# A change to a kernel

A Trainium2 kernel in Tile for eight cores. Each change is traced through the code before it is run; then its result is given, and at the end why.

## The inputs

From the reference program:

~~~python
kernel_name = 'mk_decoder_postln_d1_seqx_r8_2f1f39'
~~~

The reference program's inputs, by name, type and shape, before any split over the cores:

~~~text
x: bfloat16 [16, 64, 512]
ctx_4096: bfloat16 [16, 64, 512]
L0_attn_w_gate: bfloat16 [1376, 512]
L0_attn_w_up: bfloat16 [1376, 512]
L0_attn_w_down: bfloat16 [512, 1376]
L0_xattn_Wq: bfloat16 [512, 512]
L0_xattn_bq: bfloat16 [512]
L0_xattn_Wk: bfloat16 [512, 512]
L0_xattn_bk: bfloat16 [512]
L0_xattn_Wv: bfloat16 [512, 512]
L0_xattn_bv: bfloat16 [512]
L0_xattn_interference: bfloat16 [16, 4, 4]
L0_xattn_amp: bfloat16 [1]
L0_xattn_Wo: bfloat16 [512, 512]
L0_xattn_bo: bfloat16 [512]
L0_ffn_W_base: bfloat16 [512, 512]
L0_ffn_b_base: bfloat16 [512]
L0_ffn_W_router: bfloat16 [8, 512]
L0_ffn_lora_A: bfloat16 [8, 16, 512]
L0_ffn_lora_B: bfloat16 [8, 512, 16]
~~~

## The kernel

This version passes the check below. Lines that stand in the diff are not repeated here, as marked.

~~~python
from concourse import mybir
Alu = mybir.AluOpType
Act = mybir.ActivationFunctionType
AX = mybir.AxisListType
bf = mybir.dt.bfloat16
# ... lines 6 to 15 stand in the diff
    return {"x": (CORES, None, None), "ctx_4096": (CORES, None, None)}
def kernel(tc, ins, outs):
    with (
        tc.sbuf_pool(name="sb", bufs=1) as sb,
        tc.psum_pool(name="ps", bufs=1) as ps,
        tc.manual_schedule(),
    ):
        body(tc, tc.nc, ins, outs, sb, ps)
def body(tc, nc, ins, outs, sb, ps):
    V, S, P, T = nc.vector, nc.scalar, nc.gpsimd, nc.tensor
    x = ins["x"].rearrange("b s h -> (b s) h")
# ... lines 27 to 33 stand in the diff
        return ps.tile([128, 1024], bf, name=name, tag=tag, bufs=BUFS[tag])
    def t_load(name, src, shape, q=None):
        t = sb.tile(shape, bf, name=name)
        (q or nc.sync).dma_start(out=t[:], in_=src, transpose=True)
        return t
    def const(name, shape, dtype, value, eng=None):
        t = sb.tile(shape, dtype, name=name)
        (eng or V).memset(t[:], value)
        return t
    def keep_warm(tile, n, rhs=None, lhs=None):
        lhs = ones[:, 0:128] if lhs is None else lhs
        for _ in range(n):
            T.matmul(tile[:], lhs, ones[:] if rhs is None else rhs, start=True, stop=True, skip_group_check=True)
    def transpose4(src, tp, chunks=(0, 1, 2, 3)):
# ... lines 48 to 61 stand in the diff
    ones = const("ones", [128, 512], bf, 1.0)
    S.activation(scr[:, 0:1], scr[:, 1:2], Act.Silu)
    bias = const("bias", [128, 4, 512], bf, 0.0)
    rk = const("rk", [128, 512], bf, 0.0)
    cn = sb.tile([128, 512], bf, name="cn")
# ... lines 67 to 78 stand in the diff
    lb = sb.tile([128, 4, 8, 16], bf, name="lb")
    for c in range(4):
        nc.sync.dma_start(out=lb[:, c], in_=ins[F + "lora_B"][:, 128 * c:128 * (c + 1), :].rearrange("e p r -> p e r"))
    ident = const("ident", [128, 128], bf, 0.0, P)
    P.affine_select(ident[:], ident[:], pattern=[[-1, 128]], compare_op=Alu.not_equal, fill=1.0, base=0, channel_multiplier=1)
    P.dma_start(out=cn[:], in_=ctx)
    selh = const("selh", [16, 512], bf, 0.0, P)
    P.affine_select(
        selh[:].rearrange("p (c d) -> p c d", c=16), selh[:].rearrange("p (c d) -> p c d", c=16),
        pattern=[[-1, 16], [0, 32]], compare_op=Alu.not_equal, fill=1.0, base=0, channel_multiplier=1)
    sel = const("sel", [64, 512], bf, 0.0, P)
    P.affine_select(
        sel[:].rearrange("p (c d i) -> p c d i", c=16, d=8), sel[:].rearrange("p (c d i) -> p c d i", c=16, d=8),
        pattern=[[-4, 16], [0, 8], [-1, 4]], compare_op=Alu.not_equal, fill=1.0, base=0, channel_multiplier=1)
    mhalf = const("mhalf", [128, 1], f32, -0.5, P)
    for i, n in enumerate(("bk", "bq", "bv", "bo")):
        P.dma_start(out=bias[0:1, i, :], in_=ins[X + n][:].unsqueeze(0))
    P.dma_start(out=rk[0:1, :], in_=ins[F + "b_base"][:].unsqueeze(0))
    P.dma_start(out=wr[:], in_=ins[F + "W_router"][:, :])
    mask4 = sb.tile([128, 4], f32, name="mask4")
    V.tensor_reduce(mask4[:], ident[:].rearrange("p (g j) -> p j g", j=4), axis=AX.X, op=Alu.add)
    bdm = sb.tile([128, 32], f32, name="bdm")
# ... lines 101 to 113 stand in the diff
    transpose4(xn, xtp)
    xT = sb.tile([128, 4, 128], bf, name="xT")
    V.tensor_copy(xT[:].rearrange("p c t -> p (c t)"), xtp[:, 0:512])
    keep_warm(y1, 3)
    s16 = sb.tile([128, I], f16, name="s16")
    ab = sb.tile([128, I], f16, name="ab")
    cmp = sb.tile([128, I], f16, name="cmp")
    ones16 = const("ones16", [128, 128], f16, 1.0)
    junk = sb.tile([128, 512], f16, name="junk")
    sums = sb.tile([128, 1], f32, name="sums")
    def gate(i):
        a, b = blocks[i]
        hp = bank("sc", f"h{i}")
        for k in range(4):
            T.matmul(hp[:, 0:b - a], xT[:, k, :], wgT[i][:, k, :], start=(k == 0), stop=(k == 3))
        S.activation(s16[:, a:b], hp[:, 0:b - a], Act.Silu)
    def keys(i):
        a, b = blocks[i]
        V.tensor_scalar(ab[:, a:b].bitcast(u16), s16[:, a:b].bitcast(u16), 0x7FFF, None, op0=Alu.bitwise_and)
    n_sc = [0]
    def sc1(name):
        n_sc[0] += 1
        return sb.tile([128, 1], f32, name=f"{name}{n_sc[0]}")
    cmps = []
    def step(t, n, kt):
        c = sc1("c")
        cm = sb.tile([128, I], f16, name=f"cmp{n_sc[0]}")
        V.tensor_scalar(cm[:, 0:n], ab[:, 0:n], t[:], -float(n // 2), op0=Alu.is_gt, op1=Alu.add, accum_out=c[:])
        t2 = sc1("t")
        V.scalar_tensor_tensor(t2[:], c[:], kt, t[:], op0=Alu.mult, op1=Alu.add)
        cmps.append(cm)
        return t2
    su = sb.tile([128, I], bf, name="su")
    ub = sb.tile([128, I], bf, name="ub")
    def up(i):
        a, b = blocks[i]
        u = bank("sc", f"u{i}")
        for k in range(4):
            rhs = wuA[:, k, a:b] if i < 2 else wuB[:, k, :]
            T.matmul(u[:, 0:b - a], xT[:, k, :], rhs, start=(k == 0), stop=(k == 3))
# ... lines 154 to 160 stand in the diff
        T.matmul(apr[:, 4 * c:4 * c + 4], sel[:, 128 * c:128 * (c + 1)], inter[:], start=True, stop=True)
    T.matmul(apr[:, 16:17], ones[0:1, 0:128], amp[:], start=True, stop=True)
    keep_warm(y1, 2)
    S.activation(junk[:], s16[:, 0:512], Act.Abs, accum_out=sums[:])
    asb = sb.tile([128, 1], f32, name="asb")
    V.tensor_scalar(asb[:], apr[:, 16:17], 0.1, None, op0=Alu.mult)
    rv = sb.tile([128, 4, 4], f32, name="rv")
    V.scalar_tensor_tensor(rv[:], apr[:, 0:16].rearrange("p (c m) -> p c m", c=4), asb[:],
                           mask4[:].unsqueeze(1).to_broadcast([128, 4, 4]), op0=Alu.mult, op1=Alu.add)
    ra = sb.tile([128, 4, 4, 4], f32, name="ra")
    V.scalar_tensor_tensor(ra[:], apr[:, 32:96].rearrange("p (c j m) -> p c j m", c=4, j=4), asb[:],
                           eye4[:].unsqueeze(1).to_broadcast([128, 4, 4, 4]), op0=Alu.mult, op1=Alu.add)
    tt = sb.tile([128, 4, 4, 4], bf, name="tt")
    for m in range(4):
        V.tensor_tensor(tt[:, m], ra[:, :, :, m], rv[:, :, m].unsqueeze(2).to_broadcast([128, 4, 4]), op=Alu.mult)
    sm = sb.tile([128, 4, 4, 128], bf, name="sm")
    for m in range(4):
        P.tensor_tensor(sm[:, m].rearrange("p c (g j) -> p c g j", j=4),
                        bdmx[:].unsqueeze(1).to_broadcast([128, 4, 32, 4]),
                        tt[:, m].unsqueeze(2).to_broadcast([128, 4, 32, 4]), op=Alu.mult)
    keys(0)
    t = sc1("t")
    V.tensor_scalar(t[:], sums[:], 0.75 / 512, None, op0=Alu.mult)
    kt0 = sb.tile([128, 2], f32, name="kt0")
    V.tensor_scalar(kt0[:, 0:1], sums[:], 0.75 / 512 / 220.0, None, op0=Alu.mult)
    V.tensor_scalar(kt0[:, 1:2], sums[:], 0.75 / 512 / 440.0, None, op0=Alu.mult)
    t = step(t, 512, kt0[:, 0:1])
    t = step(t, 512, kt0[:, 0:1])
    gate(1)
    keys(1)
    keep_warm(y1, 2)
    t = step(t, 1024, kt0[:, 1:2])
    kt4 = sb.tile([128, 5], f32, name="kt4")
    V.tensor_scalar(kt4[:], gains[:], t[:], None, op0=Alu.mult)
    gate(2)
    keys(2)
    keep_warm(y1, 3)
    g = sb.tile([128, IP], bf, name="g")
    V.memset(g[:, 1280:1312], 0.0)
    R = sb.tile([128, 4, 128], bf, name="R")
    P.tensor_tensor(R[:].rearrange("p c (g j) -> p c g j", j=4), bdmx[:].unsqueeze(1).to_broadcast([128, 4, 32, 4]),
                    rv[:].unsqueeze(2).to_broadcast([128, 4, 32, 4]), op=Alu.mult)
    ctp = bank16("tp", "ctp")
    transpose4(cn, ctp)
    ctxT = sb.tile([128, 4, 128], bf, name="ctxT")
    S.copy(ctxT[:].rearrange("p c t -> p (c t)"), ctp[:, 0:512])
    wrTp = bank16("tp", "wrTp")
    for c in range(4):
        T.transpose(wrTp[:, 8 * c:8 * c + 8], wr[:, 128 * c:128 * (c + 1)], ident[0:8, 0:8])
    wrT = sb.tile([128, 4, 8], bf, name="wrT")
    S.copy(wrT[:].rearrange("p c e -> p (c e)"), wrTp[:, 0:32])
    t = step(t, I, kt4[:, 0:1])
    t = step(t, I, kt4[:, 1:2])
    up(0)
    up(1)
    keep_warm(y1, 2)
    t = step(t, I, kt4[:, 2:3])
    up(2)
    keep_warm(y1, 3, cmps[-1][:, 0:512], ones16[:])
# ... lines 220 to 240 stand in the diff
        P.memset(vbd[b][64:128, :, :, 1, 8:9], 1.0)
# ... lines 242 to 274 stand in the diff
        V.bn_stats(st[:, 1], yb[:, 0:256])
        mv = sb.tile([128, 2], f32, name=f"mv{name}")
        V.bn_aggr(mv[:], st[:])
        ve = sb.tile([128, 1], f32, name=f"ve{name}")
        if eps is None:
            V.tensor_scalar(ve[:], mv[:, 1:2], EPS, None, op0=Alu.add)
        else:
            V.tensor_tensor(ve[:], mv[:, 1:2], eps[:], op=Alu.add)
        rs = sb.tile([128, 1], f32, name=f"rs{name}")
        P.tensor_tensor(rs[:], ve[:], mhalf[:], op=Alu.pow)
        return mv, ve, rs
    def apply(ya, yb, mv, rs, name):
        nb = sb.tile([128, 1], f32, name=f"nb{name}")
        P.tensor_scalar(nb[:], mv[:, 0:1], rs[:], -1.0, op0=Alu.mult, op1=Alu.mult)
        da, db = (sb.tile([128, 256], bf, name=f"x{name}{h}") for h in "ab")
        V.tensor_scalar(da[:], ya[:, 0:256], mv[:, 0:1], rs[:], op0=Alu.subtract, op1=Alu.mult)
        S.activation(db[:], yb[:, 0:256], Act.Identity, bias=nb[:], scale=rs[:])
        return da, db
    def transpose_evac(da, db, pa, pb, name):
        res = []
        for d, p, h in ((da, pa, "a"), (db, pb, "b")):
            for c in range(2):
                T.transpose(p[:, 128 * c:128 * (c + 1)], d[:, 128 * c:128 * (c + 1)], ident[:])
            t_ = sb.tile([128, 2, 128], bf, name=f"{name}{h}")
            o, i_ = t_[:].rearrange("p c t -> p (c t)"), p[:, 0:256]
# ... lines 300 to 518 stand in the diff
    o3 = out.rearrange("(r p) f -> p r f", p=128)
    with tc.collective(replica_groups=[list(range(8))], shared_outs=[ea[:], eb[:]], sems=2) as cc:
        ra_, rb_ = cc.sems
        cc.remote_dma_broadcast_einops(ea[:], x3a[:], remote_sem=ra_, repeat="R p f -> S p R f")
        cc.remote_dma_broadcast_einops(eb[:], x3b[:], remote_sem=rb_, repeat="R p f -> S p R f")
        cc.wait_inc(ra_, 16, acquire=[ea[:]])
        cc.wait_inc(rb_, 16, acquire=[eb[:]])
    nc.sync.dma_start(out=o3[:, :, 0:256], in_=ea[:])
    nc.scalar.dma_start(out=o3[:, :, 256:512], in_=eb[:])
~~~

## The check

Each version is built for the chip and then run in the instruction-level simulator with its race detector on. The run must end, and the outputs must be finite and agree with the reference within bounds. A version can fail by a data race, a semaphore race, a deadlock, NaN or inf, wrong values, a read of memory that it has not written, or a refusal by the build. The simulator fills memory that was never written with NaN and refuses most reads of bytes that still belong to an earlier tile. Tile gives a tile its slot at its first write; tiles of one tag take their slots in the order in which the code first writes them, while other ready work may be reordered; a deadlock over slots is found when the kernel is built. The race detector takes semaphore waits and drains, with what follows from them, as order. Queue order serves between TensorE's matmuls and transposes, except in the row-tile case below; on another engine it does not order a compute instruction's write after an earlier compute instruction's read, whatever the distance. It also counts as data races, when nothing orders them, two engines on one PSUM bank and 32-partition quadrant, reads included; two matmuls from different row tiles of one tiling mode into one bank and quadrant; and two Pool instructions in which different Q7 cores both read or both write the same 16 partitions, the cores being counted from each operand's start partition. A wait on an engine's compute instruction covers its earlier compute instructions. Most reads of SBUF or PSUM bytes last written under another tensor's name are refused, padding included.

## Change 1, to the kernel above

~~~diff
--- before.py
+++ after.py
@@ -6,10 +6,14 @@
 f16 = mybir.dt.float16
 f32 = mybir.dt.float32
 u16 = mybir.dt.uint16
+i32 = mybir.dt.int32
+E = mybir.EngineType
 CORES = ("core_a", "core_b", "hbm")
 I = 1376
 IP = 1408
 EPS = 1e-5
+MISS = 4
+FLAG = 127.5
 X = "L0_xattn_"
 F = "L0_ffn_"
 def input_shard_spec():
@@ -27,7 +31,7 @@
     ctx = ins["ctx_4096"].rearrange("b s h -> (b s) h")
     wg, wu, wd = ins["L0_attn_w_gate"], ins["L0_attn_w_up"], ins["L0_attn_w_down"]
     out = outs[0].rearrange("b s h -> (b s) h")
-    BUFS = dict(sc=3, uu=3, mm=1, tp=1)
+    BUFS = dict(sc=3, uu=2, yy=2, tp=1)
     def bank(tag, name):
         return ps.tile([128, 512], f32, name=name, tag=tag, bufs=BUFS[tag])
     def bank16(tag, name):
@@ -48,14 +52,13 @@
         for c in chunks:
             T.transpose(tp[:, 128 * c:128 * (c + 1)], src[:, 128 * c:128 * (c + 1)], ident[:])
     blocks = ((0, 512), (512, 1024), (1024, I))
-    wgT = [t_load("wgT0", wg[0:512, :], [128, 4, 512], S)]
+    inter = sb.tile([64, 4], bf, name="inter")
+    nc.sync.dma_start(out=inter[:], in_=ins[X + "interference"].rearrange("h i j -> (h i) j"))
+    wgT = [t_load(f"wgT{i}", wg[a:b, :], [128, 4, b - a]) for i, (a, b) in enumerate(blocks)]
     xn = sb.tile([128, 512], bf, name="xn")
-    nc.sync.dma_start(out=xn[:], in_=x)
-    wgT += [t_load(f"wgT{i}", wg[a:b, :], [128, 4, b - a]) for i, (a, b) in list(enumerate(blocks))[1:]]
-    inter = sb.tile([64, 4], bf, name="inter")
-    P.dma_start(out=inter[:], in_=ins[X + "interference"].rearrange("h i j -> (h i) j"))
+    S.dma_start(out=xn[:], in_=x)
     inter16 = sb.tile([16, 16], bf, name="inter16")
-    P.dma_start(out=inter16[:], in_=ins[X + "interference"].rearrange("h i j -> h (i j)"))
+    S.dma_start(out=inter16[:], in_=ins[X + "interference"].rearrange("h i j -> h (i j)"))
     amp = sb.tile([1, 1], bf, name="amp")
     P.dma_start(out=amp[:], in_=ins[X + "amp"][:].unsqueeze(0))
     scr = const("scr", [128, 8], f32, 0.0)
@@ -67,12 +70,12 @@
     wr = sb.tile([8, 512], bf, name="wr")
     wuA = t_load("wuA", wu[0:1024, :], [128, 4, 1024])
     wuB = t_load("wuB", wu[1024:I, :], [128, 4, I - 1024])
-    wkT = t_load("wkT", ins[X + "Wk"][:, :], [128, 4, 512])
     wdT = sb.tile([128, 11, 512], bf, name="wdT")
     nc.sync.dma_start(out=wdT[:, 0:10, :], in_=wd[:, 0:1280], transpose=True)
     nc.sync.dma_start(out=wdT[:, 10, :], in_=wd[:, I - 128:I], transpose=True)
+    wkT = t_load("wkT", ins[X + "Wk"][:, :], [128, 4, 512])
+    wvT = t_load("wvT", ins[X + "Wv"][:, :], [128, 4, 512])
     wqT = t_load("wqT", ins[X + "Wq"][:, :], [128, 4, 512])
-    wvT = t_load("wvT", ins[X + "Wv"][:, :], [128, 4, 512])
     woT = t_load("woT", ins[X + "Wo"][:, :], [128, 4, 512])
     wbT = t_load("wbT", ins[F + "W_base"][:, :], [128, 4, 512])
     aT = t_load("aT", ins[F + "lora_A"].rearrange("e r d -> (e r) d"), [128, 4, 128])
@@ -101,13 +104,15 @@
     V.tensor_reduce(bdm[:], ident[:].rearrange("p (g j) -> p g j", j=4), axis=AX.X, op=Alu.add)
     bdmx = sb.tile([128, 32, 4], bf, name="bdmx")
     V.tensor_copy(bdmx[:], bdm[:].unsqueeze(2).to_broadcast([128, 32, 4]))
+    bdr = sb.tile([128, 4], f32, name="bdr")
+    V.tensor_reduce(bdr[:], ident[:].rearrange("p (r j) -> p r j", r=4), axis=AX.X, op=Alu.add)
     eye4 = const("eye4", [128, 4, 4], f32, 0.0)
     for j in range(4):
         V.memset(eye4[:, j, j:j + 1], 1.0)
     gains = sb.tile([128, 5], f32, name="gains")
     for i, gain in enumerate((1.0, 0.75, 0.6, 0.5, 0.4)):
         V.memset(gains[:, i:i + 1], gain / 590.0)
-    ya1, yb1 = bank("uu", "ya1"), bank("uu", "yb1")
+    ya1, yb1 = bank("yy", "ya1"), bank("yy", "yb1")
     y1 = ya1
     keep_warm(y1, 4)
     xtp = bank16("tp", "xtp")
@@ -154,7 +159,7 @@
         S.copy(ub[:, a:b], u[:, 0:b - a])
         P.tensor_tensor(su[:, a:b], s16[:, a:b], ub[:, a:b], op=Alu.mult)
     gate(0)
-    apr = bank("mm", "apr")
+    apr = bank("uu", "apr")
     for c in range(4):
         T.matmul(apr[:, 32 + 16 * c:48 + 16 * c], selh[:, 128 * c:128 * (c + 1)], inter16[:], start=True, stop=True)
     for c in range(4):
@@ -220,21 +225,7 @@
     t = step(t, I, kt4[:, 3:4])
     keep_warm(y1, 2, cmps[-1][:, 0:512], ones16[:])
     t = step(t, I, kt4[:, 4:5])
-    kp = bank("mm", "kp")
-    for c in range(4):
-        T.matmul(kp[:, 128 * c:128 * (c + 1)], bias[:, 0, 128 * c:128 * (c + 1)], ones[:, 0:128], start=True, stop=False)
-        for k in range(4):
-            T.matmul(kp[:, 128 * c:128 * (c + 1)], wkT[:, k, 128 * c:128 * (c + 1)], ctxT[:, k, :], start=False, stop=(k == 3))
-    kpre = sb.tile([128, 4, 128], bf, name="kpre")
-    S.copy(kpre[:].rearrange("p c k -> p (c k)"), kp[:])
-    k4 = [sb.tile([128, 2, 4, 64], bf, name=f"k4{c}") for c in range(4)]
-    def k4_chunk(c):
-        tile = bank("sc", f"k4p{c}")
-        for m in range(4):
-            T.matmul(tile[:, 128 * m:128 * (m + 1)], sm[:, m, c, :], kpre[:, c, :], start=True, stop=True)
-        S.copy(k4[c][:].rearrange("p b m k -> p m b k"), tile[:].rearrange("p (m b k) -> p m b k", m=4, b=2))
-    k4_chunk(0)
-    k4_chunk(1)
+    su_ok = sb.tile([128, 1], f32, name="su_ok")
     vbd = [const(f"vbd{b}", [128, 16, 2, 2, 9], bf, 0.0, P) for b in range(2)]
     for b in range(2):
         P.memset(vbd[b][0:64, :, :, 0, 8:9], 1.0)
@@ -242,33 +233,55 @@
     msm = const("msm", [128, 128], bf, 0.0, P)
     mss = const("mss", [128, 128], bf, 0.0, P)
     rw = const("rw", [128, 512], bf, 0.0, P)
-    sel2 = const("sel2", [128, 8, 2, 64], bf, 0.0, P)
-    P.affine_select(
-        sel2[:].rearrange("p n j k -> p (n j) k"), sel2[:].rearrange("p n j k -> p (n j) k"),
-        pattern=[[-1, 16], [0, 64]], compare_op=Alu.not_equal, fill=1.0, base=0, channel_multiplier=1)
-    mxq = [const(f"mxq{c}", [128, 128], bf, 0.0, P) for c in range(4)]
-    for a, b, o in ((0, 512, 0), (512, 1024, 512), (1024, 1280, 1024), (1280, I, 1312)):
-        V.tensor_scalar(cmp[:, a:b], ab[:, a:b], t[:], None, op0=Alu.is_gt)
-        V.tensor_tensor(g[:, o:o + b - a], cmp[:, a:b], su[:, a:b], op=Alu.mult)
-    gT = [sb.tile([128, 4, 128], bf, name=f"gT{q}") for q in range(3)]
-    for q in range(3):
-        lo, hi = 4 * q, min(4 * q + 4, 11)
-        tp = bank16("sc", f"gtp{q}")
-        for c in range(lo, hi):
-            T.transpose(tp[:, 128 * (c - lo):128 * (c - lo + 1)], g[:, 128 * c:128 * (c + 1)], ident[:])
-        S.copy(gT[q][:, 0:hi - lo, :].rearrange("p c t -> p (c t)"), tp[:, 0:128 * (hi - lo)])
-    k4_chunk(2)
-    k4_chunk(3)
-    S.activation(scr[:, 2:3], scr[:, 1:2], Act.Exp)
-    halves = ((ya1, slice(0, 256)), (yb1, slice(256, 512)))
-    for y, cols in halves:
-        T.matmul(y[:, 0:256], ident[:], xn[:, cols], start=True, stop=False, skip_group_check=True)
-    for y, cols in halves:
-        for c in range(8):
-            T.matmul(y[:, 0:256], gT[c // 4][:, c % 4, :], wdT[:, c, cols], start=False, stop=False, skip_group_check=True)
-    for y, cols in halves:
-        for c in range(8, 11):
-            T.matmul(y[:, 0:256], gT[c // 4][:, c % 4, :], wdT[:, c, cols], start=False, stop=(c == 10), skip_group_check=True)
+    k4 = [sb.tile([128, 2, 4, 64], bf, name=f"k4{c}") for c in range(4)]
+    kpre = sb.tile([128, 4, 128], bf, name="kpre")
+    vT = sb.tile([128, 4, 2, 64], bf, name="vT")
+    def ctx_proj(i, w, dst, name):
+        tile = bank("uu", name)
+        for c in range(4):
+            T.matmul(tile[:, 128 * c:128 * (c + 1)], bias[:, i, 128 * c:128 * (c + 1)], ones[:, 0:128], start=True, stop=False)
+            for k in range(4):
+                T.matmul(tile[:, 128 * c:128 * (c + 1)], w[:, k, 128 * c:128 * (c + 1)], ctxT[:, k, :], start=False, stop=(k == 3))
+        S.copy(dst, tile[:])
+    def k4_chunk(c):
+        tile = bank("sc", f"k4p{c}")
+        for m in range(4):
+            T.matmul(tile[:, 128 * m:128 * (m + 1)], sm[:, m, c, :], kpre[:, c, :], start=True, stop=True)
+        S.copy(k4[c][:].rearrange("p b m k -> p m b k"), tile[:].rearrange("p (m b k) -> p m b k", m=4, b=2))
+    def v_mix(b):
+        tile = bank("uu", f"vp{b}")
+        for c in range(4):
+            for j in range(2):
+                T.matmul(tile[64 * j:64 * j + 64, 128 * c:128 * (c + 1)], vT[:, c, b, :], R[:, c, :], start=True, stop=True)
+        for j in range(2):
+            pj = slice(64 * j, 64 * (j + 1))
+            src = tile[pj, :].rearrange("p (h d n j) -> p h n j d", h=16, d=8, n=2, j=2)[:, :, :, j, :]
+            S.copy(vbd[b][pj, :, :, j, 0:8], src)
+    halves = (slice(0, 256), slice(256, 512))
+    def down(tg, key, op, t, ya, yb):
+        for y, cols in zip((ya, yb), halves):
+            T.matmul(y[:, 0:256], ident[:], xn[:, cols], start=True, stop=False, skip_group_check=True)
+        for a, b, o in ((0, 512, 0), (512, 1024, 512), (1024, 1280, 1024), (1280, I, 1312)):
+            V.scalar_tensor_tensor(g[:, o:o + b - a], key[:, a:b], t[:], su[:, a:b], op0=op, op1=Alu.mult)
+        gT = [sb.tile([128, 4, 128], bf, name=f"gT{q}{tg}") for q in range(3)]
+        def g_trans(q):
+            lo, hi = 4 * q, min(4 * q + 4, 11)
+            tp = bank16("sc", f"gtp{q}{tg}")
+            for c in range(lo, hi):
+                T.transpose(tp[:, 128 * (c - lo):128 * (c - lo + 1)], g[:, 128 * c:128 * (c + 1)], ident[:])
+            S.copy(gT[q][:, 0:hi - lo, :].rearrange("p c t -> p (c t)"), tp[:, 0:128 * (hi - lo)])
+        def part(lo, hi, y, cols):
+            for c in range(lo, hi):
+                T.matmul(y[:, 0:256], gT[c // 4][:, c % 4, :], wdT[:, c, cols], start=False, stop=(c == 10), skip_group_check=True)
+        g_trans(0)
+        g_trans(1)
+        part(0, 4, ya, halves[0])
+        part(0, 4, yb, halves[1])
+        g_trans(2)
+        part(4, 8, ya, halves[0])
+        part(4, 8, yb, halves[1])
+        part(8, 11, ya, halves[0])
+        part(8, 11, yb, halves[1])
     def stats(ya, yb, name, eps):
         st = sb.tile([128, 2, 6], f32, name=f"st{name}")
         V.bn_stats(st[:, 0], ya[:, 0:256])
@@ -300,219 +313,269 @@
             V.tensor_copy(o, i_) if h == "a" else S.copy(o, i_)
             res += [t_[:, 0, :], t_[:, 1, :]]
         return res
-    mv1, ve1, rs1 = stats(ya1, yb1, "1", None)
-    x1a, x1b = apply(ya1, yb1, mv1, rs1, "1")
-    x1T = transpose_evac(x1a, x1b, bank16("tp", "x1pa"), bank16("mm", "x1pb"), "x1T")
-    qT = {}
-    def q_pair(h, on_act):
-        qp = bank("uu", f"qp{h}")
+    def q_proj(h, x1T, qbd, tg):
+        qp = bank("uu", f"qp{h}{tg}")
         for c2 in range(2):
             c = 2 * h + c2
             o = qp[:, 128 * c2:128 * (c2 + 1)]
             T.matmul(o, bias[:, 1, 128 * c:128 * (c + 1)], ones[:, 0:128], start=True, stop=False)
             for k in range(4):
                 T.matmul(o, wqT[:, k, 128 * c:128 * (c + 1)], x1T[k], start=False, stop=(k == 3))
-        t_ = sb.tile([128, 2, 128], bf, name=f"qT{h}")
-        d = t_[:].rearrange("p c t -> p (c t)")
-        S.copy(d, qp[:, 0:256]) if on_act else V.tensor_copy(d, qp[:, 0:256])
-        qT[2 * h], qT[2 * h + 1] = t_[:, 0, :], t_[:, 1, :]
-    q_pair(0, False)
-    pT, mxT, avs, oT = {}, {}, {}, {}
-    osb = [sb.tile([128, 256], bf, name=f"osb{cp}") for cp in range(2)]
-    def score_max(k):
-        for rr in range(2):
-            r = 2 * (k % 2) + rr
-            pr = slice(32 * r, 32 * r + 32)
-            sc = bank("sc", f"sc{k}{rr}")
-            for c2 in range(2):
-                c = 2 * (k // 2) + c2
-                for b in range(2):
-                    T.matmul(sc[64 * b:64 * b + 64, 256 * c2:256 * c2 + 256], qT[c][pr, 64 * b:64 * b + 64],
-                             k4[c][pr, b].rearrange("p m k -> p (m k)"), start=(c2 == 0), stop=(c2 == 1),
-                             skip_group_check=True, tile_position=(32 * r, 64 * b))
-            V.tensor_reduce(mxq[k][:, 8 * rr:8 * rr + 8], sc[:].rearrange("p (s k) -> p s k", k=64), axis=AX.X, op=Alu.max, negate=True)
-    def max_t(k):
-        tp = bank16("tp", f"mxp{k}")
-        T.transpose(tp[:, 0:128], mxq[k][:], ident[:])
-        mxT[k] = sb.tile([128, 128], bf, name=f"mxT{k}")
-        S.copy(mxT[k][:], tp[:, 0:128])
-    def exps(k):
-        pT[k] = []
-        for rr in range(2):
-            u = bank("uu", f"u{k}{rr}")
-            r = 2 * (k % 2) + rr
-            pr = slice(32 * r, 32 * r + 32)
-            for n in range(4):
-                T.matmul(u[:, 128 * n:128 * (n + 1)], sel2[:, 4 * rr + n].rearrange("p j k -> p (j k)"), mxT[k][:],
-                         start=(n == 0), stop=False, skip_group_check=True)
-            for c2 in range(2):
-                c = 2 * (k // 2) + c2
+        for c2 in range(2):
+            for b in range(2):
+                t_ = sb.tile([128, 4, 64], bf, name=f"q{h}{c2}{b}{tg}")
+                o = 128 * c2 + 64 * b
+                V.tensor_tensor(t_[:], qp[:, o:o + 64].unsqueeze(1).to_broadcast([128, 4, 64]),
+                                bdr[:].unsqueeze(2).to_broadcast([128, 4, 64]), op=Alu.mult)
+                qbd[2 * h + c2, b] = t_
+    def attention(tg, x1a, x1b, qbd, y2a, y2b, max_bias, between, av_tag):
+        ri = sb.tile([128, 4, 16], f32, name=f"ri{tg}")
+        osb = [sb.tile([128, 128], bf, name=f"osb{c}{tg}") for c in range(4)]
+        oT = [sb.tile([128, 128], bf, name=f"oT{c}{tg}") for c in range(4)]
+        pT, avs = {}, {}
+        def exps(c, b):
+            sc = bank("sc", f"sc{c}{b}{tg}")
+            if max_bias is not None:
+                max_bias(sc, c, b)
+            for mp in range(2):
+                T.matmul(sc[:, 256 * mp:256 * (mp + 1)], k4[c][:, b, 2 * mp:2 * mp + 2].rearrange("p m k -> p (m k)"),
+                         qbd[c, b][:].rearrange("p r q -> p (r q)"), start=(max_bias is None), stop=True, skip_group_check=True)
+            p = sb.tile([128, 2, 4, 64], bf, name=f"p{c}{b}{tg}")
+            S.activation(p[:].rearrange("p m r q -> p (m r q)"), sc[:], Act.Exp, scale=8.0 ** -0.5)
+            pT[c, b] = p
+        def av(c, b):
+            if b == 0:
+                avs[c] = bank(av_tag, f"av{c}{tg}")
+            for r in range(4):
                 for mp in range(2):
-                    for b in range(2):
-                        o = 256 * c2 + 128 * mp + 64 * b
-                        T.matmul(u[:, o:o + 64], k4[c][pr, b, 2 * mp:2 * mp + 2].rearrange("p m k -> p (m k)"),
-                                 qT[c][pr, 64 * b:64 * b + 64], start=False, stop=(c2 == 1 and mp == 1 and b == 1),
-                                 skip_group_check=True, tile_position=(32 * r, 0))
-            p = sb.tile([128, 2, 2, 2, 64], bf, name=f"p{k}{rr}")
-            S.activation(p[:].rearrange("p c m b q -> p (c m b q)"), u[:], Act.Exp, scale=8.0 ** -0.5)
-            pT[k].append(p)
-    def av_mm(k):
-        avs[k] = bank("mm", f"av{k}")
-        for rr in range(2):
-            for c2 in range(2):
-                h = 4 * (2 * (k // 2) + c2) + 2 * (k % 2) + rr
-                o = 36 * (2 * c2 + rr)
-                for mp in range(2):
-                    for b in range(2):
-                        T.matmul(avs[k][64 * b:64 * b + 64, o + 18 * mp:o + 18 * mp + 18], pT[k][rr][:, c2, mp, b, :],
-                                 vbd[b][:, h, mp].rearrange("p j d -> p (j d)"), start=True, stop=True)
-    def normalise(k):
-        avv = avs[k][:, 0:144].rearrange("p (c h m d) -> p c h m d", c=2, h=2, m=4)
-        ri = sb.tile([128, 2, 2, 4], f32, name=f"ri{k}")
-        V.reciprocal(ri[:].rearrange("p c h m -> p (c h) m"), avs[k][:, 0:144].rearrange("p (h m d) -> p h m d", h=4, m=4)[:, :, :, 8])
-        for c2 in range(2):
-            o = 128 * c2 + 64 * (k % 2)
-            V.tensor_tensor(osb[k // 2][:, o:o + 64].rearrange("p (h d m) -> p h m d", h=2, d=8),
-                            avv[:, c2, :, :, 0:8], ri[:, c2].unsqueeze(3).to_broadcast([128, 2, 4, 8]), op=Alu.mult)
-    def o_trans(cp):
-        tp = bank16("tp", f"otp{cp}")
-        for c2 in range(2):
-            T.transpose(tp[:, 128 * c2:128 * c2 + 128], osb[cp][:, 128 * c2:128 * c2 + 128], ident[:])
-        oT[cp] = sb.tile([128, 256], bf, name=f"oT{cp}")
-        S.copy(oT[cp][:], tp[:, 0:256])
-    def o_proj(cp):
-        for y, cols in ((y2a, slice(0, 256)), (y2b, slice(256, 512))):
-            for c2 in range(2):
-                T.matmul(y[:, 0:256], oT[cp][:, 128 * c2:128 * c2 + 128], woT[:, 2 * cp + c2, cols], start=False,
-                         stop=(cp == 1 and c2 == 1), skip_group_check=True)
-    vT = sb.tile([128, 4, 2, 64], bf, name="vT")
-    vps = {}
-    def v_pre():
-        vps[0] = bank("uu", "vps")
-        for c in range(4):
-            T.matmul(vps[0][:, 128 * c:128 * (c + 1)], bias[:, 2, 128 * c:128 * (c + 1)], ones[:, 0:128], start=True, stop=False)
-            for k in range(4):
-                T.matmul(vps[0][:, 128 * c:128 * (c + 1)], wvT[:, k, 128 * c:128 * (c + 1)], ctxT[:, k, :], start=False, stop=(k == 3))
-        S.copy(vT[:].rearrange("p c b k -> p (c b k)"), vps[0][:])
-    def v_mix(b):
-        vps[1 + b] = bank("mm", f"vp{b}")
-        for c in range(4):
-            for j in range(2):
-                T.matmul(vps[1 + b][64 * j:64 * j + 64, 128 * c:128 * (c + 1)], vT[:, c, b, :], R[:, c, :], start=True, stop=True)
-    def v_out(b):
-        for j in range(2):
-            pj = slice(64 * j, 64 * (j + 1))
-            src = vps[1 + b][pj, :].rearrange("p (h d n j) -> p h n j d", h=16, d=8, n=2, j=2)[:, :, :, j, :]
-            S.copy(vbd[b][pj, :, :, j, 0:8], src)
-    score_max(0)
-    q_pair(1, True)
-    score_max(1)
-    v_pre()
-    max_t(0)
-    score_max(2)
-    exps(0)
-    v_mix(0)
-    v_out(0)
-    max_t(1)
-    score_max(3)
-    exps(1)
-    v_mix(1)
-    v_out(1)
-    max_t(2)
-    exps(2)
-    av_mm(0)
-    normalise(0)
-    max_t(3)
-    exps(3)
-    av_mm(1)
-    normalise(1)
-    y2a, y2b = bank("sc", "y2a"), bank("sc", "y2b")
-    for y, xh, cols in ((y2a, x1a, slice(0, 256)), (y2b, x1b, slice(256, 512))):
-        T.matmul(y[:, 0:256], ident[:], xh[:], start=True, stop=False, skip_group_check=True)
-        T.matmul(y[:, 0:256], ones[:, 0:128], bias[:, 3, cols], start=False, stop=False, skip_group_check=True)
-    o_trans(0)
-    av_mm(2)
-    o_proj(0)
-    normalise(2)
+                    T.matmul(avs[c][64 * b:64 * b + 64, 36 * r + 18 * mp:36 * r + 18 * mp + 18], pT[c, b][:, mp, r, :],
+                             vbd[b][:, 4 * c + r, mp].rearrange("p j d -> p (j d)"), start=True, stop=True)
+        def normalise(c):
+            avv = avs[c][:, 0:144].rearrange("p (r m d) -> p r m d", r=4, m=4)
+            V.reciprocal(ri[:, c], avv.rearrange("p r m d -> p (r m) d")[:, :, 8])
+            V.tensor_tensor(osb[c][:].rearrange("p (r d m) -> p r d m", r=4, d=8), avv[:, :, :, 0:8].rearrange("p r m d -> p r d m"),
+                            ri[:, c].rearrange("p (r m) -> p r m", r=4).unsqueeze(2).to_broadcast([128, 4, 8, 4]), op=Alu.mult)
+        def o_trans(c):
+            tp = bank16("tp", f"otp{c}{tg}")
+            T.transpose(tp[:, 0:128], osb[c][:], ident[:])
+            V.tensor_copy(oT[c][:], tp[:, 0:128])
+        def o_proj(c):
+            for y, cols in zip((y2a, y2b), halves):
+                T.matmul(y[:, 0:256], oT[c][:], woT[:, c, cols], start=False, stop=(c == 3), skip_group_check=True)
+        exps(0, 0)
+        exps(0, 1)
+        between(0)
+        exps(1, 0)
+        av(0, 0)
+        exps(1, 1)
+        av(0, 1)
+        normalise(0)
+        between(1)
+        exps(2, 0)
+        av(1, 0)
+        exps(2, 1)
+        av(1, 1)
+        normalise(1)
+        o_trans(0)
+        between(2)
+        exps(3, 0)
+        av(2, 0)
+        exps(3, 1)
+        av(2, 1)
+        normalise(2)
+        for y, xh, cols in zip((y2a, y2b), (x1a, x1b), halves):
+            T.matmul(y[:, 0:256], ident[:], xh[:], start=True, stop=False, skip_group_check=True)
+            T.matmul(y[:, 0:256], ones[:, 0:128], bias[:, 3, cols], start=False, stop=False, skip_group_check=True)
+        o_trans(1)
+        between(3)
+        o_proj(0)
+        av(3, 0)
+        o_trans(2)
+        o_proj(1)
+        av(3, 1)
+        normalise(3)
+        o_proj(2)
+        between(4)
+        o_trans(3)
+        o_proj(3)
+        return ri
     a1b = sb.tile([128, 128], f32, name="a1b")
     w1b = sb.tile([128, 8], f32, name="w1b")
-    av_mm(3)
-    ar = bank("sc", "ar")
-    for k in range(4):
-        T.matmul(ar[:, 0:128], ones[:, 0:128], aT[:, k, :], start=(k == 0), stop=(k == 3))
-    for k in range(4):
-        T.matmul(ar[:, 128:136], ones[:, 0:128], wrT[:, k, :], start=(k == 0), stop=(k == 3))
-    lbTp = bank16("uu", "lbTp")
-    for c in range(4):
-        T.transpose(lbTp[:, 128 * c:128 * (c + 1)], lb[:, c].rearrange("p e r -> p (e r)"), ident[:])
     lbT = sb.tile([128, 512], bf, name="lbT")
-    S.mul(lbT[:], lbTp[:, 0:512], 2.0)
-    normalise(3)
-    o_trans(1)
-    wbs = bank("uu", "wbs")
-    T.matmul(wbs[:], ones[:, 0:128], wbT[:, 0, :], start=True, stop=False)
-    o_proj(1)
-    yba, ybb = (sb.tile([128, 256], bf, name=f"yb{h}") for h in "ab")
-    S.copy(ybb[:], y2b[:, 0:256])
-    V.tensor_copy(yba[:], y2a[:, 0:256])
-    for k in range(1, 3):
-        T.matmul(wbs[:], ones[:, 0:128], wbT[:, k, :], start=False, stop=False)
-    x2T = transpose_evac(yba, ybb, bank16("tp", "x2pa"), bank16("mm", "x2pb"), "x2T")
-    T.matmul(wbs[:], ones[:, 0:128], wbT[:, 3, :], start=False, stop=True)
-    mv2, ve2, rs2 = stats(y2a, y2b, "2", None)
-    V.tensor_copy(a1b[:], ar[:, 0:128])
-    V.tensor_copy(w1b[:], ar[:, 128:136])
-    P.tensor_tensor(mss[:, 0:1], ve2[:], rs2[:], op=Alu.mult)
-    nm2 = sb.tile([128, 1], f32, name="nm2")
-    V.tensor_scalar(nm2[:], mv2[:, 0:1], -1.0, None, op0=Alu.mult)
-    V.tensor_copy(msm[:, 0:1], nm2[:])
     e2 = sb.tile([128, 1], f32, name="e2")
-    V.tensor_scalar(e2[:], ve2[:], EPS, None, op0=Alu.mult)
-    S.copy(rw[0:1, :], wbs[0:1, :])
-    lg = bank("sc", "lg")
-    for c in range(4):
-        T.matmul(lg[:, 0:8], x2T[c], wrT[:, c, :], start=(c == 0), stop=(c == 3))
-    hh = bank("mm", "hh")
-    for c in range(4):
-        T.matmul(hh[:, 0:128], x2T[c], aT[:, c, :], start=(c == 0), stop=(c == 3))
+    def ffn_sums():
+        ar = bank("tp", "ar")
+        for k in range(4):
+            T.matmul(ar[:, 0:128], ones[:, 0:128], aT[:, k, :], start=(k == 0), stop=(k == 3))
+        for k in range(4):
+            T.matmul(ar[:, 128:136], ones[:, 0:128], wrT[:, k, :], start=(k == 0), stop=(k == 3))
+        V.tensor_copy(a1b[:], ar[:, 0:128])
+        V.tensor_copy(w1b[:], ar[:, 128:136])
+    def ffn_base_sums():
+        wbs = bank("sc", "wbs")
+        for k in range(4):
+            T.matmul(wbs[:], ones[:, 0:128], wbT[:, k, :], start=(k == 0), stop=(k == 3))
+        S.copy(rw[0:1, :], wbs[0:1, :])
+    def ffn_lora():
+        lbTp = bank16("sc", "lbTp")
+        for c in range(4):
+            T.transpose(lbTp[:, 128 * c:128 * (c + 1)], lb[:, c].rearrange("p e r -> p (e r)"), ident[:])
+        S.mul(lbT[:], lbTp[:, 0:512], 2.0)
+    def ffn(tg, y2a, y2b, za, zb, meanwhile=None):
+        yba, ybb = (sb.tile([128, 256], bf, name=f"yb{h}{tg}") for h in "ab")
+        S.copy(ybb[:], y2b[:, 0:256])
+        V.tensor_copy(yba[:], y2a[:, 0:256])
+        x2T = transpose_evac(yba, ybb, bank16("tp", f"x2pa{tg}"), bank16("sc", f"x2pb{tg}"), f"x2T{tg}")
+        mv2, ve2, rs2 = stats(y2a, y2b, f"2{tg}", None)
+        P.tensor_tensor(mss[:, 0:1], ve2[:], rs2[:], op=Alu.mult)
+        nm2 = sb.tile([128, 1], f32, name=f"nm2{tg}")
+        V.tensor_scalar(nm2[:], mv2[:, 0:1], -1.0, None, op0=Alu.mult)
+        V.tensor_copy(msm[:, 0:1], nm2[:])
+        V.tensor_scalar(e2[:], ve2[:], EPS, None, op0=Alu.mult)
+        lg = bank("sc", f"lg{tg}")
+        for c in range(4):
+            T.matmul(lg[:, 0:8], x2T[c], wrT[:, c, :], start=(c == 0), stop=(c == 3))
+        for c in range(4):
+            T.matmul(lg[:, 128:256], x2T[c], aT[:, c, :], start=(c == 0), stop=(c == 3))
+        zs = ((za, yba, halves[0]), (zb, ybb, halves[1]))
+        for z, yh, cols in zs:
+            T.matmul(z[:, 0:256], ident[:], yh[:], start=True, stop=False, skip_group_check=True)
+            for c in range(4):
+                T.matmul(z[:, 0:256], x2T[c], wbT[:, c, cols], start=False, stop=False, skip_group_check=True)
+        lgc = sb.tile([128, 8], f32, name=f"lgc{tg}")
+        V.scalar_tensor_tensor(lgc[:], w1b[:], nm2[:], lg[:, 0:8], op0=Alu.mult, op1=Alu.add)
+        m8 = sb.tile([128, 8], f32, name=f"m8{tg}")
+        V.max(m8[:], lgc[:])
+        ld = sb.tile([128, 8], f32, name=f"ld{tg}")
+        V.tensor_scalar(ld[:], lgc[:], m8[:, 0:1], None, op0=Alu.subtract)
+        hhc = sb.tile([128, 128], f32, name=f"hhc{tg}")
+        V.scalar_tensor_tensor(hhc[:], a1b[:], nm2[:], lg[:, 128:256], op0=Alu.mult, op1=Alu.add)
+        ex = sb.tile([128, 8], f32, name=f"ex{tg}")
+        S.activation(ex[:], ld[:], Act.Exp, scale=rs2[:])
+        wun = sb.tile([128, 8], f32, name=f"wun{tg}")
+        den = sb.tile([128, 1], f32, name=f"den{tg}")
+        V.scalar_tensor_tensor(wun[:], lgc[:], m8[:, 1:2], ex[:], op0=Alu.is_ge, op1=Alu.mult, accum_out=den[:])
+        rden = sb.tile([128, 1], f32, name=f"rden{tg}")
+        V.reciprocal(rden[:], den[:])
+        hw = sb.tile([128, 128], bf, name=f"hw{tg}")
+        V.scalar_tensor_tensor(hw[:].rearrange("p (e r) -> p e r", r=16), hhc[:].rearrange("p (e r) -> p e r", r=16), rden[:],
+                               wun[:].unsqueeze(2).to_broadcast([128, 8, 16]), op0=Alu.mult, op1=Alu.mult)
+        msp = bank16("sc", f"msp{tg}")
+        T.transpose(msp[:, 0:128], msm[:], ident[:])
+        T.transpose(msp[:, 128:256], mss[:], ident[:])
+        msT = sb.tile([128, 256], bf, name=f"msT{tg}")
+        S.copy(msT[:], msp[:, 0:256])
+        for z, yh, cols in zs:
+            T.matmul(z[:, 0:256], msT[:, 0:128], rw[:, cols], start=False, stop=False, skip_group_check=True)
+            T.matmul(z[:, 0:256], msT[:, 128:256], rk[:, cols], start=False, stop=False, skip_group_check=True)
+        hwTp = bank16("tp", f"hwTp{tg}")
+        T.transpose(hwTp[:, 0:128], hw[:], ident[:])
+        hwT = sb.tile([128, 128], bf, name=f"hwT{tg}")
+        V.tensor_copy(hwT[:], hwTp[:, 0:128])
+        for z, yh, cols in zs:
+            T.matmul(z[:, 0:256], hwT[:], lbT[:, cols], start=False, stop=True, skip_group_check=True)
+    down("", ab, Alu.is_gt, t, ya1, yb1)
+    S.activation(scr[:, 2:3], scr[:, 1:2], Act.Exp)
+    ctx_proj(0, wkT, kpre[:].rearrange("p c k -> p (c k)"), "kp")
+    mv1, ve1, rs1 = stats(ya1, yb1, "1", None)
+    k4_chunk(0)
+    k4_chunk(1)
+    x1a, x1b = apply(ya1, yb1, mv1, rs1, "1")
+    ctx_proj(2, wvT, vT[:].rearrange("p c b k -> p (c b k)"), "vps")
+    x1T = transpose_evac(x1a, x1b, bank16("tp", "x1pa"), bank16("sc", "x1pb"), "x1T")
+    qbd = {}
+    q_proj(0, x1T, qbd, "")
+    cnt = sb.tile([128, 1], f32, name="cnt")
+    V.tensor_scalar(cmp[:], ab[:], t[:], -float(I // 2), op0=Alu.is_gt, op1=Alu.add, accum_out=cnt[:])
+    cnt2 = sb.tile([128, 1], f32, name="cnt2")
+    V.tensor_tensor(cnt2[:], cnt[:], cnt[:], op=Alu.mult)
+    V.tensor_scalar(su_ok[:], cnt2[:], MISS * MISS + 0.5, None, op0=Alu.is_le)
+    y2a, y2b = bank("yy", "y2a"), bank("yy", "y2b")
+    def between(i):
+        if i == 0:
+            q_proj(1, x1T, qbd, "")
+            k4_chunk(2)
+            k4_chunk(3)
+            v_mix(0)
+            v_mix(1)
+        if i == 2:
+            ffn_sums()
+        if i == 3:
+            ffn_base_sums()
+        if i == 4:
+            ffn_lora()
+    ri = attention("", x1a, x1b, qbd, y2a, y2b, None, between, "uu")
+    riv = ri[:].rearrange("p c s -> p (c s)")
+    ric = sb.tile([128, 64], f32, name="ric")
+    V.tensor_scalar(ric[:], riv, 1e-30, 1e30, op0=Alu.max, op1=Alu.min)
+    same = sb.tile([128, 64], f32, name="same")
+    nin = sb.tile([128, 1], f32, name="nin")
+    V.scalar_tensor_tensor(same[:], ric[:], 1.0, riv, op0=Alu.mult, op1=Alu.is_equal, accum_out=nin[:])
+    okp = sb.tile([128, 1], bf, name="okp")
+    V.scalar_tensor_tensor(okp[:], nin[:], 63.5, su_ok[:], op0=Alu.is_ge, op1=Alu.mult)
     za, zb = bank("uu", "za"), bank("uu", "zb")
-    zs = ((za, yba, slice(0, 256)), (zb, ybb, slice(256, 512)))
-    for z, yh, cols in zs:
-        T.matmul(z[:, 0:256], ident[:], yh[:], start=True, stop=False, skip_group_check=True)
-        for c in range(4):
-            T.matmul(z[:, 0:256], x2T[c], wbT[:, c, cols], start=False, stop=False, skip_group_check=True)
-    lgc = sb.tile([128, 8], f32, name="lgc")
-    V.scalar_tensor_tensor(lgc[:], w1b[:], nm2[:], lg[:, 0:8], op0=Alu.mult, op1=Alu.add)
-    m8 = sb.tile([128, 8], f32, name="m8")
-    V.max(m8[:], lgc[:])
-    ld = sb.tile([128, 8], f32, name="ld")
-    V.tensor_scalar(ld[:], lgc[:], m8[:, 0:1], None, op0=Alu.subtract)
-    hhc = sb.tile([128, 128], f32, name="hhc")
-    V.scalar_tensor_tensor(hhc[:], a1b[:], nm2[:], hh[:, 0:128], op0=Alu.mult, op1=Alu.add)
-    ex = sb.tile([128, 8], f32, name="ex")
-    S.activation(ex[:], ld[:], Act.Exp, scale=rs2[:])
-    wun = sb.tile([128, 8], f32, name="wun")
-    den = sb.tile([128, 1], f32, name="den")
-    V.scalar_tensor_tensor(wun[:], lgc[:], m8[:, 1:2], ex[:], op0=Alu.is_ge, op1=Alu.mult, accum_out=den[:])
-    rden = sb.tile([128, 1], f32, name="rden")
-    V.reciprocal(rden[:], den[:])
-    hw = sb.tile([128, 128], bf, name="hw")
-    V.scalar_tensor_tensor(hw[:].rearrange("p (e r) -> p e r", r=16), hhc[:].rearrange("p (e r) -> p e r", r=16), rden[:],
-                           wun[:].unsqueeze(2).to_broadcast([128, 8, 16]), op0=Alu.mult, op1=Alu.mult)
-    msp = bank16("uu", "msp")
-    T.transpose(msp[:, 0:128], msm[:], ident[:])
-    T.transpose(msp[:, 128:256], mss[:], ident[:])
-    msT = sb.tile([128, 256], bf, name="msT")
-    S.copy(msT[:], msp[:, 0:256])
-    for z, yh, cols in zs:
-        T.matmul(z[:, 0:256], msT[:, 0:128], rw[:, cols], start=False, stop=False, skip_group_check=True)
-        T.matmul(z[:, 0:256], msT[:, 128:256], rk[:, cols], start=False, stop=False, skip_group_check=True)
-    hwTp = bank16("tp", "hwTp")
-    T.transpose(hwTp[:, 0:128], hw[:], ident[:])
-    hwT = sb.tile([128, 128], bf, name="hwT")
-    V.tensor_copy(hwT[:], hwTp[:, 0:128])
-    for z, yh, cols in zs:
-        T.matmul(z[:, 0:256], hwT[:], lbT[:, cols], start=False, stop=True, skip_group_check=True)
+    flp = bank("tp", "flp")
+    T.matmul(flp[0:1, 0:1], okp[:], ones[:, 0:1], start=True, stop=True)
+    fi = sb.tile([1, 1], i32, name="fi")
+    V.tensor_scalar(fi[:], flp[0:1, 0:1], FLAG, None, op0=Alu.is_lt)
+    ffn("", y2a, y2b, za, zb)
+    careful = nc.values_load(fi[0:1, 0:1], engines=[E.PE, E.DVE, E.Activation, E.Pool], min_val=0, max_val=1)
+    with tc.If(careful > 0):
+        key = ab[:].bitcast(u16)
+        lo = const("lo", [128, 1], f32, 0.0)
+        up_ = sb.tile([128, 1], f32, name="up_")
+        cc_ = sb.tile([128, 1], f32, name="cc_")
+        ge = sb.tile([128, 1], f32, name="ge")
+        for bit in range(14, -1, -1):
+            V.tensor_scalar(up_[:], lo[:], float(1 << bit), None, op0=Alu.add)
+            V.tensor_scalar(cmp[:], key, up_[:], 0.0, op0=Alu.is_ge, op1=Alu.add, accum_out=cc_[:])
+            V.tensor_scalar(ge[:], cc_[:], float(I // 2) - 0.5, float(1 << bit), op0=Alu.is_ge, op1=Alu.mult)
+            V.tensor_tensor(lo[:], lo[:], ge[:], op=Alu.add)
+        zc, zd = bank("yy", "yc1"), bank("yy", "yd1")
+        down("s", key, Alu.is_ge, lo, zc, zd)
+        mv1s, ve1s, rs1s = stats(zc, zd, "1s", None)
+        xa, xb = apply(zc, zd, mv1s, rs1s, "1s")
+        xTs = transpose_evac(xa, xb, bank16("tp", "x1pas"), bank16("sc", "x1pbs"), "x1Ts")
+        qs = {}
+        qbank = bank("sc", "qbank")
+        for c in range(4):
+            o = qbank[:, 128 * c:128 * (c + 1)]
+            T.matmul(o, bias[:, 1, 128 * c:128 * (c + 1)], ones[:, 0:128], start=True, stop=False)
+            for k in range(4):
+                T.matmul(o, wqT[:, k, 128 * c:128 * (c + 1)], xTs[k], start=False, stop=(k == 3))
+        for c in range(4):
+            for b in range(2):
+                t_ = sb.tile([128, 4, 64], bf, name=f"q{c}{b}s")
+                o = 128 * c + 64 * b
+                V.tensor_tensor(t_[:], qbank[:, o:o + 64].unsqueeze(1).to_broadcast([128, 4, 64]),
+                                bdr[:].unsqueeze(2).to_broadcast([128, 4, 64]), op=Alu.mult)
+                qs[c, b] = t_
+        mx = const("mx", [128, 128], bf, 0.0)
+        for c in range(4):
+            for rp in range(2):
+                sc = bank("sc", f"mxs{c}{rp}")
+                for r2 in range(2):
+                    for b in range(2):
+                        T.matmul(sc[64 * b:64 * b + 64, 256 * r2:256 * (r2 + 1)], qs[c, b][:, 2 * rp + r2, :],
+                                 k4[c][:, b].rearrange("p m k -> p (m k)"), start=True, stop=True)
+                o = 16 * c + 8 * rp
+                V.tensor_reduce(mx[:, o:o + 8], sc[:].rearrange("p (s k) -> p s k", k=64), axis=AX.X, op=Alu.max, negate=True)
+        mxp = bank16("tp", "mxp")
+        T.transpose(mxp[:, 0:128], mx[:], ident[:])
+        mxT = sb.tile([128, 128], bf, name="mxT")
+        V.tensor_copy(mxT[:], mxp[:, 0:128])
+        sel2 = const("sel2", [128, 32, 2, 64], bf, 0.0, P)
+        P.affine_select(
+            sel2[:].rearrange("p n j k -> p (n j) k"), sel2[:].rearrange("p n j k -> p (n j) k"),
+            pattern=[[-1, 64], [0, 64]], compare_op=Alu.not_equal, fill=1.0, base=0, channel_multiplier=1)
+        def max_bias(sc, c, b):
+            for mp in range(2):
+                for r in range(4):
+                    T.matmul(sc[:, 256 * mp + 64 * r:256 * mp + 64 * (r + 1)], sel2[:, 8 * c + 2 * r + mp].rearrange("p j k -> p (j k)"),
+                             mxT[:, 64 * b:64 * b + 64], start=(mp == 0 and r == 0), stop=False, skip_group_check=True)
+        y2c, y2d = bank("yy", "y2c"), bank("yy", "y2d")
+        attention("s", xa, xb, qs, y2c, y2d, max_bias, lambda i: None, "sc")
+        ffn("s", y2c, y2d, za, zb)
     mv3, ve3, rs3 = stats(za, zb, "3", e2)
     x3a, x3b = apply(za, zb, mv3, rs3, "3")
     ea, eb = (sb.tile([128, 8, 256], bf, name=f"every{h}") for h in "ab")
~~~

### Trace

1. The hunks in order.
   - Imports `i32` and `E`; constants `MISS`, `FLAG`.
   - `BUFS` becomes sc=3, uu=2, yy=2, tp=1.
   - The loads of `inter`, `wgT`, `xn` and `inter16` change queue; `wkT`, `wvT` and `wqT` change order.
   - New `bdr` [128,4]; `ya1`/`yb1` move to `yy`, `apr` to `uu`.
   - `kp` and `k4_chunk` move later; `ctx_proj`, `v_mix` and `down` become functions.
   - Attention now uses masked q tiles `qbd`, scores [key, query] and no maximum. The FFN is a function.
   - A flag `fi` is formed, and a `tc.If` recomputes carefully with `za`/`zb` shared.

2. PSUM space. Each `bank` is 512 fp32 = 2 KiB and each `bank16` is 1024 bf16 = 2 KiB. 3+2+2+1 = 8 banks, exactly the eight per partition. Does any `"mm"` remain? Every former user (`apr`, `kp`, `av`, `x1pb`, `x2pb`, `hh`, `vp`) is renamed or gone, and the printed untouched lines use only `sc` and `tp`. No missing key.

3. Slots of `uu` (2), in first-write order: apr, kp, vps, qp0, qp1, vp0, vp1, av0..av3, za, zb. `vps` takes apr's slot; apr is read into `asb`, `rv` and `ra` far earlier. `av1` is first written by `av(1, 0)`, after `normalise(0)`. `av(3, 0)` comes after `normalise(2)`. `za` and `zb` follow `normalise(3)`. Every release is traced before the write that needs it, so no cycle.

4. Slots of `yy` (2): ya1 (keep_warm), yb1 (first written in `down`), y2a, y2b, then yc1, yd1, y2c, y2d in the branch. y2a is first written after `normalise(2)`, while ya1's last reader is `apply`, earlier. yc1 needs y2a's readers (`stats` and the copies in `ffn`), which precede the If. y2c needs `apply(zc, ...)`, also earlier.

5. Slot `tp` (1), from x1pa up to the branch: x1pa, otp0, ar, otp1, otp2, otp3, flp, x2pa, hwTp. Each is evacuated before the next one's first write: `V.tensor_copy(oT[c][:], tp[:, 0:128])`, `V.tensor_copy(w1b[:], ar[:, 128:136])`, then `V.tensor_scalar(fi[:], flp[0:1, 0:1], ...)`. Closed. In the branch `sc` also carries av: sc00, sc01, sc10, av0, sc11; a score bank is freed by its own Exp, so three slots serve.

6. Are the masked queries right? `bdr[p, r]` sums `ident` over a block of 32, hence 1 where p//32 = r. The q tile [128,4,64] is q in its own 32 rows and zero elsewhere. The product with `k4[c][:, b, 2mp:2mp+2]` gives [128 (m,k), 256 (r,q)] at columns 256·mp. For mp=1 `start=True` clears the bank's bits, not its data; mp=0 was finished by then. The Trainium skill's PSUM page says `first_mm` clears bits only, so the first half stands.

7. Attention output. `pT[:, mp, r, :]` is [128,64]; `vbd[b][:, 4c+r, mp]` is 2×9 = 18 columns, and the column offset is 36r+18mp. First: r=0, mp=0 gives 0..17; middle: r=2, mp=0 gives 72..89; last: r=3, mp=1 gives 126..143. This matches `[:, 0:144]` viewed as (4,4,9). Column 8 is the sum from the memset ones. `osb` is written as (r d m), the layout the old code had per head. The operands have three free dims, as in the existing `sm` operation. Bytes and shapes agree.

8. Is `ri` fully written before `riv`? `V.reciprocal(ri[:, c], ...)` runs for c=0..3, 16 each, 64 in all. `nin` is 64 when all lie within 1e-30..1e30, and 63.5 is the bar. The accumulator sums as `den` does. `okp` is bf16, values 0 or 1, and the ones matmul counts to 128 against 127.5. `flp` is a [1,1] output, K=128, one group, read by VectorE from PSUM. Legal.

9. Overflow: could Exp without a maximum yield inf? It would need scaled scores above about 88. q comes from a post-norm x1 and the factor is 8^-0.5. The inputs' scale is not printed; for ordinary weights this is distant, though an inf here would be met before the fallback.

10. `down`: `g` is written by scalar_tensor_tensor with `ab > t` times `su`. Blocks land at 0, 512, 1024 and 1312; the last has 96 columns, 1312..1407, and the gap 1280..1311 is memset. wdT chunk 10 holds rows 1248..1375, so its first 32 meet zeros. Chunks: q=2 covers 8..10, and only three of its four slots are read. Both y groups start with `ident` × `xn`; no other start touches those banks until the next tile.

11. First readers. `a1b`, `w1b` come from `ffn_sums` at between(2); `rw` row 0 from between(3); `lbT` from between(4); all before `ffn`. `lg` is read at 0:8 and 128:256, both written by finished groups. `vT` is written by `ctx_proj(2, ...)` before `v_mix`; `k4[2]`, `k4[3]` come in between(0), before `exps(2, 0)`. No unwritten byte.

12. Bank conflicts. `y2b` is read by ScalarE (`ybb`) and VectorE (`bn_stats`), and `yb1` likewise by statistics and `apply`. Both pairs lie in one named tensor, so two engines' accesses to it are serialized. Row tiles: the old 32-row score tiles with `tile_position` are gone; scores, `max_bias` and av contract K=128. `v_mix` and av differ only by column tile, in separate quadrants.

13. DMA. All transposing loads are now on `nc.sync`, one stream; wgT0 left the ScalarE queue. That removes the two-stream hazard the DMA page describes rather than adding one. `xn` and `inter16` are plain copies.

14. The branch. `careful` is loaded on PE, DVE, Activation and Pool, and the body's operations use only those. There is no DMA or sync instruction inside. If entered, 15 bit steps build `lo` from 2^14 down; all keys are below 2^15, exact in fp32. `sel2` row 16c+4r+2mp+j matches `mx` column 16c+8rp+4r2+m. `max_bias` starts only at mp=0, r=0, later pieces overwrite cleared bits, and the score then adds. `ffn("s")` restarts `za`, `zb` with `start=True` and rewrites `e2`. Either path leaves finite, written tiles.

15. How the builder treats a conditional under `manual_schedule`, with the SP engine lacking the value, is not shown. No printed line makes it fail.

16. SBUF growth is about 30 KiB (`p`, q, `sel2`, second copies). The visible large tiles come to roughly 180 KiB against 208. The margin is not within 5 KiB.

17. Weighing. No certain fault was found. The riskiest new access is the unshifted Exp into bf16, tested only afterwards by `ric`/`same`; next is the conditional with shared `za`/`zb`, closed by the `start=True` of `ffn`. The forecast is a pass, with the left-over risk in the branch machinery and the range of scores.

Verdict before the run: it passes the check (chance of passing: 69 in 100).

### Result

The version passed the check.

## Why change 1 passed

A near version deadlocked:

~~~text
concourse.bass_interp.DeadlockException: Deadlock detected!
Tile av0s_1166 (needed by I-1167, InstMatmult from kernel.py::351) is waiting for a slot of tag 'uu' of pool 'ps' (bufs=2); all of that tag's slots are held by za_781, zb_782.
If the tiles on a line above must be live at the same time, raise bufs= for their tag or give some of them another tag.
Core 0, ins I-1168, InstMatmult from kernel.py::351 deadlocked waiting for instruction I-1167, InstMatmult from kernel.py::351 to start in instruction I-1168
Core 0, ins I-1169, InstMatmult from kernel.py::351 deadlocked waiting for instruction I-1168, InstMatmult from kernel.py::351 to start in instruction I-1169
[cut]
~~~

From that version to this one:

~~~diff
--- before.py
+++ after.py
@@ -329,5 +329,5 @@
                                 bdr[:].unsqueeze(2).to_broadcast([128, 4, 64]), op=Alu.mult)
                 qbd[2 * h + c2, b] = t_
-    def attention(tg, x1a, x1b, qbd, y2a, y2b, max_bias, between):
+    def attention(tg, x1a, x1b, qbd, y2a, y2b, max_bias, between, av_tag):
         ri = sb.tile([128, 4, 16], f32, name=f"ri{tg}")
         osb = [sb.tile([128, 128], bf, name=f"osb{c}{tg}") for c in range(4)]
@@ -346,5 +346,5 @@
         def av(c, b):
             if b == 0:
-                avs[c] = bank("uu", f"av{c}{tg}")
+                avs[c] = bank(av_tag, f"av{c}{tg}")
             for r in range(4):
                 for mp in range(2):
@@ -505,5 +505,5 @@
         if i == 4:
             ffn_lora()
-    ri = attention("", x1a, x1b, qbd, y2a, y2b, None, between)
+    ri = attention("", x1a, x1b, qbd, y2a, y2b, None, between, "uu")
     riv = ri[:].rearrange("p c s -> p (c s)")
     ric = sb.tile([128, 64], f32, name="ric")
@@ -575,5 +575,5 @@
                              mxT[:, 64 * b:64 * b + 64], start=(mp == 0 and r == 0), stop=False, skip_group_check=True)
         y2c, y2d = bank("yy", "y2c"), bank("yy", "y2d")
-        attention("s", xa, xb, qs, y2c, y2d, max_bias, lambda i: None)
+        attention("s", xa, xb, qs, y2c, y2d, max_bias, lambda i: None, "sc")
         ffn("s", y2c, y2d, za, zb)
     mv3, ve3, rs3 = stats(za, zb, "3", e2)
~~~

The riskiest place is PSUM slot supply inside `with tc.If(careful > 0)`. `za` and `zb` are first written by `ffn("", y2a, y2b, za, zb)` before the branch and read after the join by `stats(za, zb, "3", e2)`, so through the whole branch they hold both slots of `uu` (`uu=2`). Any new `uu` tile in the branch could never get a slot.

The branch takes none: `zc`, `zd`, `y2c`, `y2d` use `yy`; `qbank`, the `mxs` and score banks and the `gtp` tiles use `sc`; and `attention("s", xa, xb, qs, y2c, y2d, max_bias, lambda i: None, "sc")` sends `av` to `sc` through `avs[c] = bank(av_tag, f"av{c}{tg}")`.

The near version had `bank("uu", f"av{c}{tg}")` for both calls. Its message names exactly this: `av0s_1166` waits for tag `uu`, "all of that tag's slots are held by za_781, zb_782". The rule, from the code and the message: a slot is freed only after its tile's last access, and here that lies after the branch. The first call may keep `"uu"`, since `za` and `zb` are not yet written there. With `sc=3`, one held `av` bank leaves two for scores, each freed by its Exp.

On a chip. No chip run of this version is shown, and a pass in the simulator leaves that open.

The trace in hindsight. The forecast was right. Step 5 touched the deciding line ("In the branch `sc` also carries av") and counted the three slots, but neither it nor step 3 said that `za` and `zb` hold both `uu` slots across the branch, which is why the tag matters. Its order "sc00, sc01, sc10, av0, sc11" recounts correctly.

Step 11's "all before `ffn`", step 2's 3+2+2+1 = 8 and step 7's last columns 126..143 recount correctly. Step 1 is wrong on one name: `v_mix` was already a function before the change, and it now takes in what `v_out` did. 

Step 9 rested on unprinted input scale, step 15 on unseen builder behaviour, and step 16 on an estimate. The pass settles step 15 for building. Whether the check entered the branch is not shown, so the careful path's values are not settled by this result.

To carry over. When a helper that allocates PSUM tiles is reused inside a conditional, list the tiles live across the conditional by tag, and check that each tag the helper asks for still has a slot that can be freed before the join.
